# A change to a kernel

A Trainium2 kernel in raw Bass. Each change is traced through the code before it is run; then its result is given, and at the end why.

## The inputs

The reference program's inputs, by name, type and shape:

~~~text
L0_attn_x: float32 [8, 512, 128]
L0_attn_P_q: float32 [16, 128, 64]
L0_attn_P_k: float32 [16, 128, 64]
L0_attn_P_v: float32 [16, 128, 64]
L0_attn_P_o: float32 [16, 128, 64]
L0_ffn_Wqkv: float32 [6, 128, 3072]
L0_ffn_q_scale: float32 [6, 64]
L0_ffn_k_scale: float32 [6, 64]
L0_ffn_Wo: float32 [6, 1024, 128]
L0_ffn_ln_g: float32 [6, 128]
L0_ffn_ln_b: float32 [6, 128]
L0_ffn_W1: float32 [6, 128, 682]
L0_ffn_b1: float32 [6, 682]
L0_ffn_W2: float32 [6, 341, 128]
L0_ffn_b2: float32 [6, 128]
~~~

## The kernel

This version passes the check below. Parts that the changes do not touch are left out, as marked.

~~~python
from contextlib import ExitStack
import numpy as np
import concourse.bass as bass
from concourse import mybir
F32 = mybir.dt.float32
F32R = mybir.dt.float32r
BF16 = mybir.dt.bfloat16
ALU = mybir.AluOpType
ACT = mybir.ActivationFunctionType
AX = mybir.AxisListType
NB = 8
T = 512
D = 128
P = 128
MT = T // P
H = 16
DH = 64
DEPTH = 6
WIN = 32
# ... lines 20 to 24 left out
XC = WIN + T
DI = int(D * 4 * 2 / 3)
FCH = [(o, min(P, DI - o)) for o in range(0, DI, P)]
NF = len(FCH)
# ... lines 29 to 31 left out
def ge(engine, sem, count):
    if isinstance(count, int) and count <= 0:
        return
    engine.wait_ge(sem, count)
# ... lines 36 to 39 left out
        self.batch = b + c // STEPS
# ... lines 41 to 43 left out
def at(b, j, lag):
    c = j - lag
    if isinstance(b, int) and not 0 <= b * STEPS + c < NB * STEPS:
        return None
    return At(b, c)
def every_step(engine, step, drain):
    for b in range(2):
        for j in range(STEPS):
            step(b, j, b)
    with engine.Fori(1, NB // 2) as i:
        for odd in range(2):
            for j in range(STEPS):
# ... lines 56 to 61 stand in the diff
def first_attention(nc, dram, X, ident, banks):
    with ExitStack() as ctx:
        sb = lambda name, shape, dt=F32: ctx.enter_context(nc.sbuf_tensor("f_" + name, shape, dt))
        sem = lambda name: ctx.enter_context(nc.semaphore("f_" + name))
        pq_sb, pk_sb = sb("pq_sb", [DH, H * D]), sb("pk_sb", [DH, H * D])
        pv_sb = sb("pv_sb", [P, H * DH])
        po_sb = sb("po_sb", [P, 8, D])
        mh, ml = sb("mh", [P, H, D], F32R), sb("ml", [P, H, D], F32R)
        pvh, pvl = sb("pvh", [P, H * DH], F32R), sb("pvl", [P, H * DH], F32R)
        x_cur = sb("x_cur", [P, T])
        xh, xl = sb("xh", [P, 2, T], F32R), sb("xl", [P, 2, T], F32R)
        yh, yl = sb("yh", [P, 2, T], F32R), sb("yl", [P, 2, T], F32R)
# ... lines 74 to 82 left out
        xn = sb("xn", [P, T])
        st, ag = sb("st", [P, MT, 6]), sb("ag", [P, MT, 2])
        ve, rstd, mhalf = sb("ve", [P, MT]), sb("rstd", [P, MT]), sb("mhalf", [P, MT])
        p_y, p_s, p_v, p_t, p_z = banks[0], banks[1:5], banks[5], banks[6], banks[7]
        loaded, m_made, w_hi, w_lo, masks_made = (sem(n) for n in ("loaded", "m_made", "w_hi", "w_lo", "masks_made"))
# ... lines 88 to 91 left out
        v_ready, v_out, o_ready, ot_ready, ot_out, z_ready = (sem(n) for n in ("v_ready", "v_out", "o_ready", "ot_ready", "ot_out", "z_ready"))
        sum_ready, stats_ready, aggr_ready, var_ready, rstd_ready, x_out = (sem(n) for n in ("sum_ready", "stats_ready", "aggr_ready", "var_ready", "rstd_ready", "x_out"))
        half_set = sem("half_set")
        with nc.Block() as block:
            @block.sync
            def _(sp):
                for dst, src in ((X[:, :].rearrange("p (n d) -> p n d", d=D), dram["x"]), (pq_sb[:, :], dram["pqt"]),
                                 (pk_sb[:, :], dram["pkt"]), (pv_sb[:, :], dram["pv"]),
                                 (po_sb[:, :, :], dram["po"]), (mask_f[:, :], dram["causal"])):
                    sp.dma_start(dst, src).then_inc(loaded, 16)
                sp.wait_ge(loaded, 96)
                with sp.Fori(1, NB) as b:
                    sp.wait_ge(xt_ready, b)
                    sp.dma_start(x_cur[:, :], tokens(X, b)).then_inc(xc_ready, 16)
                sp.wait_ge(xt_ready, NB)
                sp.dma_start(x_cur[:, :], tokens(X, NB - 1)).then_inc(xc_ready, 16)
            @block.tensor
            def _(pe):
# ... lines 110 to 115 left out
                def transpose_x(b):
                    ge(pe, xc_ready, b * 16)
                    x = X if isinstance(b, int) and b == 0 else x_cur
                    for i in range(MT):
                        ins = pe.transpose(p_t[:, i * P:(i + 1) * P], x[:, i * P:(i + 1) * P], ident[:, :])
                    ins.then_inc(xt_ready, 1)
                transpose_x(0)
                pe.wait_ge(w_lo, 5)
                pe.wait_ge(masks_made, 2)
                def step(b, j, odd):
                    a = at(b, j, 0)
                    def next_x():
# ... lines 128 to 143 left out
                    def projected():
                        if a:
# ... lines 146 to 150 left out
                            pe.matmul(p_y[:, :], mh[:, a.pos, :], xl[:, odd, :], start=False, stop=True).then_inc(y_ready, 1)
                    def values():
                        if a and j >= 8:
                            i, half = divmod(j - 8, 2)
# ... lines 155 to 158 left out
                            pe.matmul(p_v[:, :], xh[:, odd, q], pvl[:, c], start=False, stop=True).then_inc(v_ready, 1)
                    def out_projection():
                        o = at(b, j, STEPS)
                        if o and 5 <= j < 13:
                            i, half = divmod(j - 5, 2)
# ... lines 164 to 184 left out
            def _(act):
# ... lines 186 to 191 left out
                def high_x(b, odd):
                    act.wait_ge(xt_ready, b + 1)
                    act.activation(xh[:, odd, :], p_t[:, :], ACT.Copy).then_inc(xh_ready, 1)
                high_x(0, 0)
                def step(b, j, odd):
                    a = at(b, j, 0)
                    if a and j == F_XT:
                        high_x(b + 1, 1 - odd)
                    def high_y():
                        if a:
                            act.wait_ge(y_ready, a.k + 1)
                            ge(act, logits_ready, (a.k - 1) * MT)
                            act.activation(yh[:, a.par, :], p_y[:, :], ACT.Copy).then_inc(yh_ready, 1)
                    def exps():
                        s = at(b, j, F_LOGITS)
                        if s:
                            for i in range(MT):
                                act.wait_ge(max_ready, s.k * MT + i + 1)
                                ge(act, diag_ready, (s.k - 2) * MT + i + 1)
                                if i == 0:
                                    ge(act, rec_ready, s.k - 3)
                                w = (i + 1) * P
                                act.activation(E[:, s.par, i, 0:w], p_s[i][:, 0:w], ACT.Exp, bias=negmax[:, s.par, i:i + 1],
                                               accum_out=esum[:, s.pos % 4, i:i + 1]).then_inc(exp_ready, 1)
                    def values():
                        if a and j >= 8:
                            i, half = divmod(j - 8, 2)
                            act.wait_ge(v_ready, b * 8 + j - 7)
                            ge(act, o_ready, (b - 1) * 8 + j - 7)
                            act.activation(V[:, i, half * T:half * T + T], p_v[:, :], ACT.Copy).then_inc(v_out, 1)
                    def transposed():
                        o = at(b, j, STEPS)
                        if o and 4 <= j < 12:
                            act.wait_ge(ot_ready, o.batch * 8 + j - 3)
                            ge(act, z_ready, o.batch * 8 + j - 5)
                            act.activation(OT[:, j % 2, :, :], p_t[:, :].rearrange("p (c t) -> p c t", c=4),
                                           ACT.Copy).then_inc(ot_out, 1)
                    for stage in (high_y, exps, transposed, values):
                        stage()
                every_step(act, step, STEPS)
            @block.gpsimd
            def _(pool):
                pool.memset(mhalf[:, :], -0.5).then_inc(half_set, 1)
                pool.wait_ge(half_set, 1)
                def step(b, j, odd):
                    o = at(b, j, STEPS)
                    if o and 3 <= j < 11:
                        i, half = divmod(j - 3, 2)
                        pool.wait_ge(v_out, o.batch * 8 + j - 2)
                        pool.wait_ge(all_ready, o.batch + 1)
                        ge(pool, ot_ready, o.batch * 8 + j - 4)
                        heads = prob_all[:, i, 8 * half:8 * half + 8].unsqueeze(2).to_broadcast([P, 8, DH])
                        pool.tensor_tensor(O[:, half, :].rearrange("p (h f) -> p h f", f=DH),
                                           V[:, i, half * T:half * T + T].rearrange("p (h f) -> p h f", f=DH),
                                           heads, ALU.mult).then_inc(o_ready, 1)
                    if o and j == 13:
                        pool.wait_ge(var_ready, o.batch + 1)
                        pool.tensor_tensor(rstd[:, :], ve[:, :], mhalf[:, :], ALU.pow).then_inc(rstd_ready, 1)
                every_step(pool, step, STEPS)
            @block.vector
            def _(dve):
# ... lines 253 to 262 left out
                def low_x(b, odd):
                    dve.wait_ge(xh_ready, b + 1)
                    dve.tensor_tensor(xl[:, odd, :], p_t[:, :], xh[:, odd, :].bitcast(F32), ALU.subtract).then_inc(xl_ready, 1)
                low_x(0, 0)
                def step(b, j, odd):
# ... lines 268 to 270 left out
                    def low_y():
                        if a:
                            dve.wait_ge(yh_ready, a.k + 1)
                            dve.tensor_tensor(yl[:, a.par, :], p_y[:, :], yh[:, a.par, :].bitcast(F32),
                                              ALU.subtract).then_inc(yl_ready, 1)
                    def diagonals():
                        g = at(b, j, F_DIAGONAL)
                        if g:
                            for i in range(MT):
# ... lines 280 to 283 left out
                                dve.scalar_tensor_tensor(diag_only[:, i, :], E[:, g.par, i, i * P:(i + 1) * P], 1.0, ident[:, :], ALU.mult,
                                                         ALU.mult, accum_out=ediag[:, g.par, i:i + 1]).then_inc(diag_ready, 1)
                    def maxima():
# ... lines 287 to 294 left out
                    def probs():
                        r = at(b, j, F_PROB)
                        if r:
# ... lines 298 to 300 left out
                            dve.tensor_tensor(prob[:, :, r.pos], ediag[:, r.par, :], erec[:, r.par, :],
                                              ALU.mult).then_inc(prob_ready, 1)
# ... lines 303 to 306 left out
                    def norms():
                        o = at(b, j, STEPS)
                        if o and j == 13:
                            dve.wait_ge(z_ready, (o.batch + 1) * 8)
                            ge(dve, x_out, o.batch)
                            dve.tensor_tensor(xn[:, :], tokens(X, o.batch), p_z[:, :], ALU.add).then_inc(sum_ready, 1)
                            dve.wait_ge(sum_ready, o.batch + 1)
# ... lines 314 to 319 left out
def statistics(dve, x, st, ag, ve, stats_ready, aggr_ready, var_ready, n):
    for i in range(MT):
        ins = dve.bn_stats(st[:, i, :], x[:, i * D:(i + 1) * D])
    ins.then_inc(stats_ready, 1)
    dve.wait_ge(stats_ready, n + 1)
    dve.memset(ve[:, :], 0.0)
    for i in range(MT):
        ins = dve.bn_aggr(ag[:, i, :], st[:, i, :])
    ins.then_inc(aggr_ready, 1)
    dve.wait_ge(aggr_ready, n + 1)
    dve.tensor_scalar(ve[:, :], ag[:, :, 1], LN_EPS, None, ALU.add).then_inc(var_ready, 1)
def normalise(dve, x, ag, rstd, rstd_ready, out, done, n):
    dve.wait_ge(rstd_ready, n + 1)
    for i in range(MT):
        ins = dve.tensor_scalar(out[:, i * D:(i + 1) * D], x[:, i * D:(i + 1) * D], ag[:, i, 0:1], rstd[:, i:i + 1],
                                ALU.subtract, ALU.mult)
    ins.then_inc(done, 1)
class Weights:
    def __init__(self, nc, ctx):
        sb = lambda name, shape: ctx.enter_context(nc.sbuf_tensor(name, shape, F32))
# ... lines 340 to 342 left out
        self.w1 = sb("w_w1", [P, 2 * DI])
        self.w2 = sb("w_w2", [P, NF, D])
        self.cols = sb("w_cols", [P, 2 + 2 * NF])
# ... lines 346 to 352 left out
XT_STEP = 5
LAG_R, LAG_A, LAG_T, LAG_S, LAG_E, LAG_PT, LAG_O, LAG_Y = 1, 2, 3, 7, 8, 10, 11, 15
def attention_buffers(nc, ctx):
    made = {}
    def sb(name, shape, dt=F32):
        made[name] = ctx.enter_context(nc.sbuf_tensor("a_" + name, shape, dt))
    for n in ("wh", "wl"):
        sb(n, [P, G, 3 * CQ], F32R)
    for n in ("tabs_c", "tabs_s", "rot_c", "rot_s"):
        sb(n, [P, MT, 2, DH])
    sb("masks_f", [P, 2, 4 * KW])
    sb("masks", [P, 2, 4 * KW], F32R)
# ... lines 365 to 372 stand in the diff
    for n in ("ssq", "ssqc", "rn"):
        sb(n, [P, 2, 2 * HG])
    for n in ("qn", "u", "v", "r"):
        sb(n, [P, 2, 2 * CQ])
    sb("QT", [P, 2, 2, WP, P])
    sb("KT", [P, 2, 2, XC])
    sb("V", [KW, G, WP, CQ])
# ... lines 380 to 386 left out
def attention_constants(nc, dram, ctx, A, ident):
    sem = lambda name: ctx.enter_context(nc.semaphore("c_" + name))
    loaded, zeroed, made = sem("loaded"), sem("zeroed"), sem("made")
    with nc.Block() as block:
        @block.sync
        def _(sp):
            for dst, src in ((A["tabs_c"][:, :, :, :], "rot_cos"), (A["tabs_s"][:, :, :, :], "rot_sin"),
                             (A["masks_f"][:, :, :], "windows")):
                sp.dma_start(dst, dram[src]).then_inc(loaded, 16)
        @block.gpsimd
        def _(pool):
            pool.memset(A["minus_half"][:, :], -0.5).then_inc(zeroed, 1)
            pool.memset(A["QT"][:, :, :, :, :], 0.0).then_inc(zeroed, 1)
            pool.memset(A["KT"][:, :, :, 0:WIN], 0.0).then_inc(zeroed, 1)
            pool.wait_ge(zeroed, 3)
        @block.vector
# ... lines 403 to 412 stand in the diff
            act.activation(A["wh"][:, g, :], w.qkv[:, g, :], ACT.Copy).then_inc(S["aw_hi"], 1)
        if dve:
            dve.wait_ge(S["aw_hi"], g + 1)
            dve.tensor_tensor(A["wl"][:, g, :], w.qkv[:, g, :], A["wh"][:, g, :].bitcast(F32), ALU.subtract)
    if dve and groups[1] == G:
        rot_c, rot_s, tabs_c, tabs_s = A["rot_c"], A["rot_s"], A["tabs_c"], A["tabs_s"]
        dve.tensor_tensor(rot_c[:, :, :, :].rearrange("p m s f -> p m (s f)"),
                          tabs_c[:, :, :, :].rearrange("p m s f -> p m (s f)"),
                          w.scales[:, :, :].rearrange("p s f -> p (s f)").unsqueeze(1).to_broadcast([P, MT, 2 * DH]),
                          ALU.mult)
        swap = lambda x: x.rearrange("p s (h f) -> p s h f", h=2)
        for m in range(MT):
            dve.tensor_tensor(swap(rot_s[:, m, :, :]), swap(tabs_s[:, m, :, :]), swap(w.scales[:, :, :])[:, :, ::-1, :],
                              ALU.mult)
# ... lines 427 to 455 stand in the diff
                def next_x():
                    if a and j == XT_STEP:
                        ge(pe, S["v_out"], a.k)
                        transpose_x(b + 1)
                def project():
                    if a:
                        if j == 0:
                            pe.wait_ge(S["xl"], b + 1)
                        ge(pe, S["sq"], a.k - 1)
                        ge(pe, S["qn"], a.k - 1)
                        m, g = slice(WIN + a.m * P, WIN + (a.m + 1) * P), a.g
                        pe.matmul(p_qk[a.par][:, :], xh[:, odd, m], wh[:, g, 0:2 * CQ], start=True, stop=False)
                        pe.matmul(p_qk[a.par][:, :], xl[:, odd, m], wh[:, g, 0:2 * CQ], start=False, stop=False)
                        pe.matmul(p_qk[a.par][:, :], xh[:, odd, m], wl[:, g, 0:2 * CQ], start=False, stop=True).then_inc(S["qk"], 1)
                def values():
                    if a:
# ... lines 472 to 478 stand in the diff
                            to = p_v[0:WIN if n else P, n * CQ:(n + 1) * CQ]
                            pe.matmul(to, xh[:, odd, m], wh[:, g, c], start=True, stop=False)
                            pe.matmul(to, xl[:, odd, m], wh[:, g, c], start=False, stop=False)
                            ins = pe.matmul(to, xh[:, odd, m], wl[:, g, c], start=False, stop=True)
                        ins.then_inc(S["v"], 1)
                def outputs():
                    o = at(b, j, LAG_O)
                    if o:
                        pe.wait_ge(S["pt_out"], o.k + 1)
                        pe.wait_ge(S["v_out"], o.k - o.m + 4)
                        ge(pe, S["o_out"], o.k)
                        hp, half = divmod(o.m, 2)
# ... lines 491 to 494 left out
                def output_projection():
                    y = at(b, j, LAG_Y)
                    if y:
                        pe.wait_ge(S["o_out"], y.k - y.m + 4)
# ... lines 499 to 506 left out
                def transpose_probs():
                    t = at(b, j, LAG_PT)
                    if t:
                        pe.wait_ge(S["pn"], t.k + 1)
# ... lines 511 to 513 left out
                        ins.then_inc(S["pt"], 1)
# ... lines 515 to 523 left out
                def logits():
                    s = at(b, j, LAG_S)
                    if s:
                        pe.wait_ge(S["k_out"], s.k - s.m + 4)
                        pe.wait_ge(S["q_out"], s.k - s.m + 4)
                        ge(pe, S["exp"], s.k)
                        hp, half = divmod(s.m, 2)
                        pe.matmul(p_s[:, 0:4 * KW], ident_r[:, :], masks[:, int(half > 0), :], start=True, stop=True)
                        for n in range(4):
                            first = 64 * (4 * half + n)
                            ins = pe.matmul(p_s[:, n * KW:(n + 1) * KW], QT[:, s.gpar, hp, 4 * half + n, :],
                                            KT[:, s.gpar, hp, first:first + KW], start=False, stop=True,
                                            skip_group_check=True)
                        ins.then_inc(S["logits"], 1)
                for stage in (project, next_x, outputs, transpose_probs, transpose_qk, values, logits, output_projection):
                    stage()
            transpose_x(0)
# ... lines 541 to 559 stand in the diff
                        act.wait_ge(S["v"], v_.k + 1)
                        ge(act, S["o"], v_.k - v_.m - 12)
                        pair = 2 * v_.m
                        act.activation(V[:, v_.g, pair, :], p_v[0:KW, 0:CQ], ACT.Copy)
                        if v_.m:
                            act.activation(V[64:KW, v_.g, pair - 1, :], p_v[0:WIN, 0:CQ], ACT.Copy)
                        if v_.m == MT - 1:
                            act.activation(V[64:KW, v_.g, pair + 1, :], p_v[0:WIN, CQ:], ACT.Copy)
                        act.activation(V[0:64, v_.g, pair + 1, :], p_v[64:P, 0:CQ], ACT.Copy).then_inc(S["v_out"], 1)
                def squares():
                    if a:
                        act.wait_ge(S["qk"], a.k + 1)
                        ge(act, S["summed"], a.k)
                        act.activation(sq[:, :], p_qk[a.par][:, :], ACT.Square).then_inc(S["sq"], 1)
                def exps():
                    s = at(b, j, LAG_E)
                    if s:
                        act.wait_ge(S["max"], s.k + 1)
                        ge(act, S["pn"], s.k - 1)
                        for n in range(4):
                            ins = act.activation(E[:, s.par, n, :], p_s[:, n * KW:(n + 1) * KW], ACT.Exp,
                                                 bias=negmax[:, s.par, n:n + 1], accum_out=esum[:, s.par, n:n + 1])
                        ins.then_inc(S["exp"], 1)
                def outputs():
                    o = at(b, j, LAG_O)
                    if o:
                        act.wait_ge(S["o"], o.k + 1)
                        ge(act, S["y"], o.k - o.m - 4)
                        hp, half = divmod(o.m, 2)
# ... lines 589 to 593 left out
                        ins.then_inc(S["o_out"], 1)
                def probs():
                    t = at(b, j, LAG_PT)
                    if t:
                        act.wait_ge(S["pt"], t.k + 1)
                        ge(act, S["o"], t.k - 1)
                        act.activation(PT[:, t.par, :, :], p_p[0:KW, :].rearrange("p (n q) -> p n q", n=4),
                                       ACT.Copy).then_inc(S["pt_out"], 1)
                def keys():
                    t = at(b, j, LAG_T)
                    if t:
# ... lines 605 to 607 left out
                        act.activation(KT[:, t.gpar, :, c:c + P], p_t[:, 2 * P:].rearrange("p (h t) -> p h t", h=2),
                                       ACT.Copy).then_inc(S["k_out"], 1)
# ... lines 610 to 613 left out
        def _(pool):
            def step(b, j, odd):
                def rotate():
                    a = at(b, j, LAG_R)
                    if a:
                        pool.wait_ge(S["qn"], a.k + 1)
                        ge(pool, S["r"], a.k - 1)
                        view = lambda x: x[:, a.par, :].rearrange("p (s h f) -> p s h f", s=2, h=HG)
                        tab = rot_c[:, a.m, :, :].unsqueeze(2).to_broadcast([P, 2, HG, DH])
                        pool.tensor_tensor(view(u), view(qn), tab, ALU.mult).then_inc(S["u"], 1)
                def power():
                    a = at(b, j, 0)
                    if a:
                        pool.wait_ge(S["red"], a.k + 1)
                        ge(pool, S["qn"], a.k - 1)
                        pool.tensor_tensor(rn[:, a.par, :], ssqc[:, a.par, :], minus_half[:, :], ALU.pow).then_inc(S["rn"], 1)
                def probs():
                    s = at(b, j, LAG_E)
                    if s:
                        pool.wait_ge(S["rec"], s.k + 1)
                        ge(pool, S["pt"], s.k - 1)
                        pool.tensor_tensor(PN[:, s.par, :, :], E[:, s.par, :, :],
                                           erec[:, s.par, :].unsqueeze(2).to_broadcast([P, 4, KW]),
                                           ALU.mult).then_inc(S["pn"], 1)
                for stage in (rotate, power, probs):
                    stage()
# ... lines 640 to 658 stand in the diff
                        dve.wait_ge(S["logits"], s.k + 1)
                        ge(dve, S["exp"], s.k - 1)
                        dve.tensor_reduce(negmax[:, s.par, :], p_s[:, 0:4 * KW].rearrange("p (n k) -> p n k", n=4), AX.X,
                                          ALU.max, negate=True).then_inc(S["max"], 1)
                def add():
                    c = at(b, j, LAG_A)
                    if c:
# ... lines 666 to 668 left out
                        dve.tensor_tensor(r[:, c.par, :], u[:, c.par, :], v[:, c.par, :], ALU.add).then_inc(S["r"], 1)
                def units():
                    c = at(b, j, LAG_R)
                    if c:
                        dve.wait_ge(S["rn"], c.k + 1)
# ... lines 674 to 676 left out
                        dve.tensor_tensor(heads(qn[:, c.par, :]), heads(p_qk[c.par][:, :]),
                                          rn[:, c.par, :].unsqueeze(2).to_broadcast([P, 2 * HG, DH]),
                                          ALU.mult).then_inc(S["qn"], 1)
                def sines():
                    c = at(b, j, LAG_R)
                    if c:
                        dve.wait_ge(S["qn"], c.k + 1)
# ... lines 684 to 687 left out
                        dve.tensor_tensor(halves(v[:, c.par, :]), halves(qn[:, c.par, :])[:, :, :, ::-1, :], tab,
                                          ALU.mult).then_inc(S["v_rot"], 1)
                def norms():
                    if a:
                        dve.wait_ge(S["sq"], a.k + 1)
                        ge(dve, S["red"], a.k - 1)
                        dve.tensor_reduce(ssq[:, a.par, :], sq[:, :].rearrange("p (h f) -> p h f", f=DH), AX.X,
                                          ALU.add).then_inc(S["summed"], 1)
                        dve.wait_ge(S["summed"], a.k + 1)
                        ge(dve, S["rn"], a.k - 1)
                        dve.tensor_scalar(ssqc[:, a.par, :], ssq[:, a.par, :], 1e-24, None, ALU.max).then_inc(S["red"], 1)
                def queries():
                    t = at(b, j, LAG_T)
                    if t:
                        dve.wait_ge(S["k_out"], t.k + 1)
# ... lines 703 to 707 left out
                        ins.then_inc(S["q_out"], 1)
                def reciprocals():
                    s = at(b, j, LAG_E)
                    if s:
                        dve.wait_ge(S["exp"], s.k + 1)
                        ge(dve, S["pn"], s.k - 1)
                        dve.reciprocal(erec[:, s.par, :], esum[:, s.par, :]).then_inc(S["rec"], 1)
                def residual():
                    y = at(b, j, LAG_Y)
# ... lines 717 to 726 stand in the diff
    return made, list(made.values())
def clear(nc, sems):
    for s in sems:
        nc.sync.sem_clear(s)
    nc.all_engine_barrier()
def feed_forward(nc, dram, X, ident, banks, A, w, layer, S):
# ... lines 733 to 800 stand in the diff
                        pe.wait_ge(S["h"], b * NF + c + 1)
                        for i in range(MT):
# ... lines 803 to 845 stand in the diff
                    for c, (o, n) in enumerate(FCH):
                        dve.wait_ge(S["up"], b * 2 * NF + 2 * c + 2)
# ... lines 848 to 883 stand in the diff
        sb = lambda name, shape: ctx.enter_context(nc.sbuf_tensor("n_" + name, shape, F32))
        sem = lambda name: ctx.enter_context(nc.semaphore("n_" + name))
        y, x0 = sb("y", [P, NB, T]), sb("x0", [P, NB, T])
        x0_loaded, sum_ready = sem("x0_loaded"), sem("sum_ready")
        st, ag = sb("st", [P, NB, MT, 6]), sb("ag", [P, NB, MT, 2])
        ve, rstd, minus_half = sb("ve", [P, NB, MT]), sb("rstd", [P, NB, MT]), sb("minus_half", [P, MT])
        stats_ready, aggr_ready, var_ready, rstd_ready, y_ready, half_set, stored = (
            sem(n) for n in ("stats_ready", "aggr_ready", "var_ready", "rstd_ready", "y_ready", "half_set", "stored"))
        with nc.Block() as block:
            @block.vector
            def _(dve):
                for b in range(NB + 1):
                    if b < NB:
                        dve.wait_ge(x0_loaded, 16)
                        dve.tensor_tensor(X[:, b * T:(b + 1) * T], X[:, b * T:(b + 1) * T], x0[:, b, :],
                                          ALU.add).then_inc(sum_ready, 1)
# ... lines 900 to 904 left out
            def _(pool):
                pool.memset(minus_half[:, :], -0.5).then_inc(half_set, 1)
                pool.wait_ge(half_set, 1)
                for b in range(NB):
                    pool.wait_ge(var_ready, b + 1)
                    pool.tensor_tensor(rstd[:, b, :], ve[:, b, :], minus_half[:, :], ALU.pow).then_inc(rstd_ready, 1)
            @block.sync
            def _(sp):
                sp.dma_start(x0[:, :, :], X0.rearrange("p (b t) -> p b t", b=NB)).then_inc(x0_loaded, 16)
                for b in range(NB):
                    sp.wait_ge(y_ready, b + 1)
                    sp.dma_start(out[:, b * MT:(b + 1) * MT, :], y[:, b, :].rearrange("p (n d) -> p n d", d=D)).then_inc(stored, 16)
                sp.wait_ge(stored, 16 * NB)
def build(nc, dram, out):
    with ExitStack() as ctx:
        X = ctx.enter_context(nc.sbuf_tensor("X", [P, NB * T], F32))
        ident = ctx.enter_context(nc.sbuf_tensor("ident", [P, P], F32))
        banks = [ctx.enter_context(nc.psum_tensor(f"bank{i}", [P, 512], F32)) for i in range(8)]
        X0 = nc.dram_tensor("x0_kept", (P, NB * T), F32).ap()
        ident_loaded = ctx.enter_context(nc.semaphore("ident_loaded"))
        with nc.Block() as block:
            @block.sync
            def _(sp):
                sp.dma_start(ident[:, :], dram["ident"]).then_inc(ident_loaded, 16)
                sp.wait_ge(ident_loaded, 16)
        first_attention(nc, dram, X, ident, banks)
        with ExitStack() as inner:
            w = Weights(nc, inner)
            A = attention_buffers(nc, inner)
            attention_constants(nc, dram, inner, A, ident)
            SA, sa = semaphores(nc, inner, "a_", ATTENTION_SEMS)
            SF, sf = semaphores(nc, inner, "d_", FEED_FORWARD_SEMS)
            kept = inner.enter_context(nc.semaphore("kept"))
            with nc.Block() as block:
                @block.sync
                def _(sp):
                    for dst, src in w.attention_loads(dram, DEPTH - 1) + ((w.out[:, :, :], dram["wo"][DEPTH - 1]),):
                        sp.dma_start(dst, src).then_inc(SF["weights"], 16)
                    sp.dma_start(X0, X[:, :]).then_inc(kept, 16)
                    sp.wait_ge(kept, 16)
                @block.scalar
                def _(act):
                    act.wait_ge(SF["weights"], 48)
                    split_attention_weights(A, w, SF, (0, G), act=act)
                @block.vector
                def _(dve):
                    dve.wait_ge(SF["weights"], 48)
# ... lines 952 to 959 left out
def tables():
# ... lines 961 to 965 left out
    half = np.arange(0, DH, 2, dtype=f)
# ... lines 967 to 970 left out
    scale = base[None] ** ((t - f(T // 2)) / f(WIN // 2))[:, None]
    scale = np.concatenate([scale] * 2, 1)
# ... lines 973 to 977 left out
def kernel(**inputs):
# ... lines 979 to 983 left out
    wo = x[f + "Wo"].reshape(DEPTH, 8, P, D).transpose(0, 2, 1, 3)
# ... lines 985 to 987 left out
    cols = np.zeros((DEPTH, P, 2 + 2 * NF), np.float32)
# ... lines 989 to 1004 left out
    dram = {n[3:]: nc.dram_tensor(n, a.shape, F32, kind="ExternalInput").ap() for n, a in arrays.items()}
# ... lines 1006 to 1010 left out
~~~

## The check

Each version is built for the chip and then run in the instruction-level simulator with its race detector on. The run must end, and the outputs must be finite and agree with the reference within bounds. A version can fail by a data race, a semaphore race, a deadlock, NaN or inf, wrong values, a read of memory that it has not written, or a refusal by the build. The simulator fills memory that was never written with NaN and refuses most reads of bytes that still belong to an earlier tile.

## Change 1, to the kernel above

~~~diff
--- before.py
+++ after.py
@@ -56,6 +56,12 @@
                 step(i * 2 + odd, j, odd)
     for j in range(drain):
         step(NB, j, 0)
+def shifted_loads(sp, x_sh, X, batch, done):
+    src, dst = tokens(X, batch).rearrange("p (m d) -> p m d", d=D), x_sh.rearrange("p (m d) -> p m d", d=D)
+    half = D // 2
+    sp.dma_start(dst[:, :, 0:half], src[:, :, 0:half]).then_inc(done, 16)
+    sp.dma_start(dst[1:P, :, half:D], src[0:P - 1, :, half:D]).then_inc(done, 16)
+    sp.dma_start(dst[0:1, 1:MT, half:D], src[P - 1:P, 0:MT - 1, half:D]).then_inc(done, 16)
 def tokens(X, batch):
     return X[:, batch * T:(batch + 1) * T] if isinstance(batch, int) else X[:, bass.ts(batch, T)]
 F_XT, F_LOGITS, F_DIAGONAL, F_PROB = 14, 1, 2, 2
@@ -365,8 +371,7 @@
     sb("ident_r", [P, P], F32R)
     sb("minus_half", [P, 2 * HG])
     sb("first_exp", [P, 1])
-    sb("x_cur", [P, T])
-    sb("xs", [P, T])
+    sb("x_sh", [P, 2, T])
     for n in ("xh", "xl"):
         sb(n, [P, 2, XC], F32R)
     sb("sq", [P, 2 * CQ])
@@ -403,10 +408,12 @@
         def _(dve):
             for n in ("xh", "xl"):
                 dve.memset(A[n][:, :, 0:WIN + 2].bitcast(F32), 0.0).then_inc(made, 1)
+            for i in range(2):
+                dve.memset(A["x_sh"][0:1, i, 0:D], 0.0).then_inc(made, 1)
             dve.tensor_copy(A["ident_r"][:, :], ident[:, :]).then_inc(made, 1)
             dve.wait_ge(loaded, 48)
             dve.tensor_copy(A["masks"][:, :, :], A["masks_f"][:, :, :]).then_inc(made, 1)
-            dve.wait_ge(made, 4)
+            dve.wait_ge(made, 6)
 def split_attention_weights(A, w, S, groups, act=None, dve=None):
     for g in range(*groups):
         if act:
@@ -427,29 +434,29 @@
 def windowed_attention(nc, X, ident, banks, A, w, dram, layer, S):
     wh, wl, rot_c, rot_s, masks, ident_r, minus_half = (
         A[n] for n in ("wh", "wl", "rot_c", "rot_s", "masks", "ident_r", "minus_half"))
-    x_cur, xs, xh, xl, sq, ssq, ssqc, rn, qn, u, v, r = (
-        A[n] for n in ("x_cur", "xs", "xh", "xl", "sq", "ssq", "ssqc", "rn", "qn", "u", "v", "r"))
+    x_sh, xh, xl, sq, ssq, ssqc, rn, qn, u, v, r = (
+        A[n] for n in ("x_sh", "xh", "xl", "sq", "ssq", "ssqc", "rn", "qn", "u", "v", "r"))
     QT, KT, V, E, PN, negmax, esum, erec, PT, OT = (
         A[n] for n in ("QT", "KT", "V", "E", "PN", "negmax", "esum", "erec", "PT", "OT"))
     p_qk, p_v, p_t, p_s, p_p, p_o, p_y = banks[0:2], banks[2], banks[3], banks[4], banks[5], banks[6], banks[7]
     with nc.Block() as block:
         @block.sync
         def _(sp):
+            shifted_loads(sp, x_sh[:, 0, :], X, 0, S["xc"])
             for dst, src in w.feed_forward_loads(dram, layer) + w.attention_loads(dram, layer):
                 sp.dma_start(dst, src).then_inc(S["weights"], 16)
             with sp.Fori(1, NB) as b:
                 sp.wait_ge(S["xt"], b)
-                sp.dma_start(x_cur[:, :], tokens(X, b)).then_inc(S["xc"], 16)
+                shifted_loads(sp, x_sh[:, 0, :], X, b, S["xc"])
             sp.wait_ge(S["xt"], NB)
-            sp.dma_start(x_cur[:, :], tokens(X, NB - 1)).then_inc(S["xc"], 16)
+            shifted_loads(sp, x_sh[:, 0, :], X, NB - 1, S["xc"])
             sp.wait_ge(S["weights"], 96)
         @block.tensor
         def _(pe):
             def transpose_x(b):
-                ge(pe, S["xc"], b * 16)
-                x = X if isinstance(b, int) and b == 0 else x_cur
+                pe.wait_ge(S["xc"], (b + 1) * 48)
                 for i in range(MT):
-                    ins = pe.transpose(p_v[:, i * P:(i + 1) * P], x[:, i * P:(i + 1) * P], ident[:, :])
+                    ins = pe.transpose(p_v[:, i * P:(i + 1) * P], x_sh[:, 0, i * P:(i + 1) * P], ident[:, :])
                 ins.then_inc(S["xt"], 1)
             def step(b, j, odd):
                 a = at(b, j, 0)
@@ -472,7 +479,7 @@
                         g = a.g
                         ge(pe, S["v_out"], a.k)
                         if j in (0, XT_STEP):
-                            pe.wait_ge(S["xs"], b + 1 + (j > 0))
+                            pe.wait_ge(S["xl"], b + 1 + (j > 0))
                         c = slice(2 * CQ, 3 * CQ)
                         for n in range(1 + (a.m == MT - 1)):
                             m = slice((a.m + n) * P, (a.m + n) * P + (WIN if n else P))
@@ -541,19 +548,16 @@
             every_step(pe, step, LAG_Y + 1)
         @block.scalar
         def _(act):
-            def shift_x(b):
+            def high_x(b, odd):
                 act.wait_ge(S["xt"], b + 1)
-                ge(act, S["xl"], b)
-                act.activation(xs[0:64, :], p_v[0:64, :], ACT.Copy)
-                act.activation(xs[64:P, 1:T], p_v[64:P, 0:T - 1], ACT.Copy).then_inc(S["xs"], 1)
+                act.activation(xh[:, odd, WIN:XC], p_v[:, :], ACT.Copy).then_inc(S["xh"], 1)
             act.activation(A["first_exp"][:, :], minus_half[:, 0:1], ACT.Exp)
-            act.wait_ge(S["x_pad"], 1)
-            shift_x(0)
+            high_x(0, 0)
             def step(b, j, odd):
                 a = at(b, j, 0)
                 def next_x():
                     if a and j == XT_STEP:
-                        shift_x(b + 1)
+                        high_x(b + 1, 1 - odd)
                 def values():
                     v_ = at(b, j, 1)
                     if v_:
@@ -640,19 +644,16 @@
             every_step(pool, step, LAG_Y + 1)
         @block.vector
         def _(dve):
-            def split_x(b, odd):
-                dve.wait_ge(S["xs"], b + 1)
-                dve.tensor_copy(xh[:, odd, WIN:XC], xs[:, :]).then_inc(S["xh"], 1)
+            def low_x(b, odd):
                 dve.wait_ge(S["xh"], b + 1)
-                dve.tensor_tensor(xl[:, odd, WIN:XC], xs[:, :], xh[:, odd, WIN:XC].bitcast(F32),
+                dve.tensor_tensor(xl[:, odd, WIN:XC], p_v[:, :], xh[:, odd, WIN:XC].bitcast(F32),
                                   ALU.subtract).then_inc(S["xl"], 1)
-            dve.memset(xs[:, 0:1], 0.0).then_inc(S["x_pad"], 1)
-            split_x(0, 0)
+            low_x(0, 0)
             def step(b, j, odd):
                 a = at(b, j, 0)
                 def next_x():
-                    if a and j == XT_STEP + 1:
-                        split_x(b + 1, 1 - odd)
+                    if a and j == XT_STEP:
+                        low_x(b + 1, 1 - odd)
                 def maxima():
                     s = at(b, j, LAG_E)
                     if s:
@@ -717,10 +718,10 @@
                     if y and y.pos == STEPS - 1:
                         dve.wait_ge(S["y"], y.k + 1)
                         dve.tensor_tensor(tokens(X, y.batch), tokens(X, y.batch), p_y[:, :], ALU.add).then_inc(S["x_out"], 1)
-                for stage in (maxima, add, units, sines, reciprocals, norms, queries, next_x, residual):
+                for stage in (maxima, add, units, next_x, sines, reciprocals, norms, queries, residual):
                     stage()
             every_step(dve, step, LAG_Y + 1)
-ATTENTION_SEMS = ("x_pad xs xc weights xt xh xl k_out q_out pt_out v_out o_out o y pn pt exp "
+ATTENTION_SEMS = ("xc weights xt xh xl k_out q_out pt_out v_out o_out o y pn pt exp "
                   "logits r qkt sq qn qk v max red u rec rn v_rot summed x_out").split()
 def semaphores(nc, ctx, prefix, names):
     made = {n: ctx.enter_context(nc.semaphore(prefix + n)) for n in names}
@@ -733,68 +734,56 @@
     with ExitStack() as ctx:
         sb = lambda name, shape, dt=F32: ctx.enter_context(nc.sbuf_tensor("d_" + name, shape, dt))
         w1h, w1l = sb("w1h", [P, 2 * DI], F32R), sb("w1l", [P, 2 * DI], F32R)
+        bias = sb("bias", [P, 2 * NF])
         minus_half = sb("minus_half", [P, MT])
-        x_cur, y = A["x_cur"], A["sq"]
-        xs, xn = A["v"][:, 0, :], A["r"][:, 0, :]
-        st, ag = sb("st", [P, MT, 6]), sb("ag", [P, MT, 2])
-        ve, rstd = sb("ve", [P, MT]), sb("rstd", [P, MT])
-        xt, xh, xl = sb("xt", [P, T]), sb("xh", [P, T], F32R), sb("xl", [P, T], F32R)
+        x_sh, y, xn = A["x_sh"], A["sq"], A["r"]
+        st, ag = sb("st", [P, 2, MT, 6]), sb("ag", [P, 2, MT, 2])
+        ve, rstd = sb("ve", [P, 2, MT]), sb("rstd", [P, 2, MT])
+        xh, xl = sb("xh", [P, 2, T], F32R), sb("xl", [P, 2, T], F32R)
         gate, h = sb("gate", [P, NF, T]), sb("h", [P, NF, T])
-        p_x, p_n, p_h, p_y = banks[0], banks[1], banks[2:6], banks[7]
-        p_r = banks[6]
-        def every_batch(engine, step):
-            for n in range(4):
-                step(n)
-            with engine.Fori(4, NB) as n:
-                step(n)
-            for n in range(NB, NB + 3):
+        p_b, p_x, p_h, p_y = banks[0], banks[1:3], banks[3:7], banks[7]
+        def every_batch(step):
+            for n in range(NB + 2):
                 step(n)
         def run_stages(n, stages):
             for stage, lag in stages:
-                if not isinstance(n, int) or 0 <= n - lag < NB:
+                if 0 <= n - lag < NB:
                     stage(n - lag)
         with nc.Block() as block:
             @block.sync
             def _(sp):
-                sp.dma_start(w.out[:, :, :], dram["wo"][layer]).then_inc(S["weights"], 16)
-                with sp.Fori(1, NB) as b:
-                    sp.wait_ge(S["xt"], b)
-                    sp.dma_start(x_cur[:, :], tokens(X, b)).then_inc(S["xc"], 16)
+                for b in range(NB):
+                    ge(sp, S["normed"], b - 1)
+                    shifted_loads(sp, x_sh[:, b % 2, :], X, b, S[f"xc{b % 2}"])
+                    if b == 1:
+                        sp.dma_start(w.out[:, :, :], dram["wo"][layer]).then_inc(S["weights"], 16)
                 sp.wait_ge(S["weights"], 16)
             @block.tensor
             def _(pe):
-                def transpose_x(b):
-                    ge(pe, S["xc"], b * 16)
-                    ge(pe, S["xs"], b)
-                    x = X if isinstance(b, int) and b == 0 else x_cur
+                def biases():
+                    for c, (o, n) in enumerate(FCH):
+                        for part in range(2):
+                            col, k = slice(DI * (1 - part) + o, DI * (1 - part) + o + n), 2 * c + part
+                            ins = pe.matmul(p_b[0:n, k:k + 1], w.w1[:, col], w.cols[:, 1:2], start=True, stop=True)
+                    ins.then_inc(S["shift"], 1)
+                def turn(b):
+                    pe.wait_ge(S["normed"], b + 1)
+                    ge(pe, S["xl"], b - 1)
                     for i in range(MT):
-                        ins = pe.transpose(p_x[:, i * P:(i + 1) * P], x[:, i * P:(i + 1) * P], ident[:, :])
-                    ins.then_inc(S["xt"], 1)
-                def back(b):
-                    pe.wait_ge(S["xs"], b + 1)
-                    ge(pe, S["normed"], b)
-                    for i in range(MT):
-                        ins = pe.transpose(p_n[:, i * P:(i + 1) * P], xs[:, i * P:(i + 1) * P], ident[:, :])
-                    ins.then_inc(S["back"], 1)
-                def again(b):
-                    pe.wait_ge(S["normed"], b + 1)
-                    ge(pe, S["affine"], b)
-                    for i in range(MT):
-                        ins = pe.transpose(p_r[:, i * P:(i + 1) * P], xn[:, i * P:(i + 1) * P], ident[:, :])
+                        ins = pe.transpose(p_x[b % 2][:, i * P:(i + 1) * P], xn[:, b % 2, i * P:(i + 1) * P], ident[:, :])
                     ins.then_inc(S["again"], 1)
                 def up(b):
                     pe.wait_ge(S["xl"], b + 1)
-                    if isinstance(b, int) and b == 0:
+                    if b == 0:
                         pe.wait_ge(S["w_lo"], 1)
                     for c, (o, n) in enumerate(FCH):
                         for part in range(2):
                             bank = p_h[2 * (c % 2) + part]
-                            if c >= 2:
-                                pe.wait_ge(S["h"] if part else S["gate"], NF * b + c - 1)
+                            ge(pe, S["h"] if part else S["gate"], NF * b + c - 1)
                             col = slice(DI * (1 - part) + o, DI * (1 - part) + o + n)
-                            pe.matmul(bank[0:n, :], w1h[:, col], xh[:, :], start=True, stop=False)
-                            pe.matmul(bank[0:n, :], w1l[:, col], xh[:, :], start=False, stop=False)
-                            pe.matmul(bank[0:n, :], w1h[:, col], xl[:, :], start=False, stop=True).then_inc(S["up"], 1)
+                            pe.matmul(bank[0:n, :], w1h[:, col], xh[:, b % 2, :], start=True, stop=False)
+                            pe.matmul(bank[0:n, :], w1l[:, col], xh[:, b % 2, :], start=False, stop=False)
+                            pe.matmul(bank[0:n, :], w1h[:, col], xl[:, b % 2, :], start=False, stop=True).then_inc(S["up"], 1)
                 def down(b):
                     ge(pe, S["x_out"], b)
                     for c, (o, n) in enumerate(FCH):
@@ -803,43 +792,36 @@
                             ins = pe.matmul(p_y[:, i * P:(i + 1) * P], h[0:n, c, i * P:(i + 1) * P], w.w2[0:n, c, :],
                                             start=(c + i == 0), stop=(c == NF - 1), skip_group_check=True)
                     ins.then_inc(S["down"], 1)
+                biases()
                 def step(n):
-                    run_stages(n, ((transpose_x, 0), (up, 3), (back, 1), (again, 2), (down, 3)))
-                every_batch(pe, step)
+                    run_stages(n, ((turn, 0), (up, 1), (down, 1)))
+                every_batch(step)
             @block.scalar
             def _(act):
-                def shift(b):
-                    act.wait_ge(S["xt"], b + 1)
-                    ge(act, S["back"], b)
-                    act.activation(xs[0:64, :], p_x[0:64, :], ACT.Copy)
-                    act.activation(xs[64:P, 1:T], p_x[64:P, 0:T - 1], ACT.Copy).then_inc(S["xs"], 1)
+                def high(b):
+                    act.wait_ge(S["again"], b + 1)
+                    ge(act, S["up"], (b - 1) * 2 * NF)
+                    act.activation(xh[:, b % 2, :], p_x[b % 2][:, :], ACT.Copy).then_inc(S["xh"], 1)
                 def gates(b):
                     for c, (o, n) in enumerate(FCH):
                         act.wait_ge(S["up"], b * 2 * NF + 2 * c + 1)
+                        ge(act, S["h"], (b - 1) * NF + c + 1)
                         act.activation(gate[0:n, c, :], p_h[2 * (c % 2)][0:n, :], ACT.Gelu,
-                                       bias=w.cols[0:n, 2 + 2 * c:3 + 2 * c]).then_inc(S["gate"], 1)
-                def affine(b):
-                    act.wait_ge(S["again"], b + 1)
-                    ge(act, S["xl"], b)
-                    act.activation(xt[:, :], p_r[:, :], ACT.Identity, scale=w.cols[:, 0:1],
-                                   bias=w.cols[:, 1:2]).then_inc(S["affine"], 1)
+                                       bias=bias[0:n, 2 * c:2 * c + 1]).then_inc(S["gate"], 1)
                 def step(n):
-                    run_stages(n, ((gates, 3), (affine, 2), (shift, 0)))
-                    if isinstance(n, int) and n < 2:
+                    run_stages(n, ((high, 0), (gates, 1)))
+                    if n < 2:
                         split_attention_weights(A, w, S, (2 * n, 2 * n + 2), act=act)
-                act.activation(w1h[:, :], w.w1[:, :], ACT.Copy).then_inc(S["w_hi"], 1)
-                act.wait_ge(S["pads"], 1)
-                every_batch(act, step)
+                act.activation(w1h[:, :], w.w1[:, :], ACT.Copy, scale=w.cols[:, 0:1]).then_inc(S["w_hi"], 1)
+                act.wait_ge(S["biased"], 2)
+                every_batch(step)
             @block.gpsimd
             def _(pool):
                 pool.memset(minus_half[:, :], -0.5).then_inc(S["const_made"], 1)
                 pool.wait_ge(S["const_made"], 1)
-                def power(b):
+                for b in range(NB):
                     pool.wait_ge(S["var"], b + 1)
-                    pool.tensor_tensor(rstd[:, :], ve[:, :], minus_half[:, :], ALU.pow).then_inc(S["rstd"], 1)
-                power(0)
-                with pool.Fori(1, NB) as b:
-                    power(b)
+                    pool.tensor_tensor(rstd[:, b % 2, :], ve[:, b % 2, :], minus_half[:, :], ALU.pow).then_inc(S["rstd"], 1)
             @block.vector
             def _(dve):
                 def products(b):
@@ -848,36 +830,42 @@
                         dve.wait_ge(S["gate"], b * NF + c + 1)
                         ge(dve, S["down"], b)
                         dve.scalar_tensor_tensor(h[0:n, c, :], p_h[2 * (c % 2) + 1][0:n, :],
-                                                 w.cols[0:n, 3 + 2 * c:4 + 2 * c], gate[0:n, c, :], ALU.add,
+                                                 bias[0:n, 2 * c + 1:2 * c + 2], gate[0:n, c, :], ALU.add,
                                                  ALU.mult).then_inc(S["h"], 1)
                 def stats(b):
-                    dve.wait_ge(S["back"], b + 1)
-                    ge(dve, S["normed"], b)
-                    statistics(dve, p_n, st, ag, ve, S["stats"], S["aggr"], S["var"], b)
-                def split(b):
-                    dve.wait_ge(S["affine"], b + 1)
-                    ge(dve, S["up"], b * 2 * NF)
-                    dve.tensor_copy(xh[:, :], xt[:, :]).then_inc(S["xh"], 1)
+                    dve.wait_ge(S[f"xc{b % 2}"], 48 * (b // 2 + 1))
+                    i = b % 2
+                    statistics(dve, x_sh[:, i, :], st[:, i], ag[:, i], ve[:, i], S["stats"], S["aggr"], S["var"], b)
+                def norm(b):
+                    ge(dve, S["again"], b - 1)
+                    i = b % 2
+                    normalise(dve, x_sh[:, i, :], ag[:, i], rstd[:, i], S["rstd"], xn[:, i, :], S["normed"], b)
+                def low(b):
                     dve.wait_ge(S["xh"], b + 1)
-                    dve.tensor_tensor(xl[:, :], xt[:, :], xh[:, :].bitcast(F32), ALU.subtract).then_inc(S["xl"], 1)
+                    ge(dve, S["up"], (b - 1) * 2 * NF)
+                    dve.tensor_tensor(xl[:, b % 2, :], p_x[b % 2][:, :], xh[:, b % 2, :].bitcast(F32),
+                                      ALU.subtract).then_inc(S["xl"], 1)
                 def residual(b):
                     dve.wait_ge(S["down"], b + 1)
                     dve.tensor_tensor(y[:, :].rearrange("p (i d) -> p i d", d=D), p_y[:, :].rearrange("p (i d) -> p i d", d=D),
                                       w.b2[:, :].unsqueeze(1).to_broadcast([P, MT, D]), ALU.add).then_inc(S["x_out"], 1)
                     dve.wait_ge(S["x_out"], b + 1)
                     dve.tensor_tensor(tokens(X, b), tokens(X, b), y[:, :], ALU.add).then_inc(S["x_added"], 1)
-                def norm(b):
-                    ge(dve, S["again"], b)
-                    normalise(dve, p_n, ag, rstd, S["rstd"], xn[:, :], S["normed"], b)
                 def step(n):
-                    run_stages(n, ((products, 3), (stats, 1), (split, 2), (residual, 3), (norm, 1)))
-                    if isinstance(n, int) and n < 4:
+                    run_stages(n, ((norm, 0), (low, 0), (stats, -1), (products, 1), (residual, 1)))
+                    if n < 4:
                         split_attention_weights(A, w, S, (n, n + 1), dve=dve)
-                dve.memset(xs[:, 0:1], 0.0).then_inc(S["pads"], 1)
+                stats(0)
                 dve.wait_ge(S["w_hi"], 1)
-                dve.tensor_tensor(w1l[:, :], w.w1[:, :], w1h[:, :].bitcast(F32), ALU.subtract).then_inc(S["w_lo"], 1)
-                every_batch(dve, step)
-FEED_FORWARD_SEMS = ("aw_hi weights xc xt xs back normed again affine xl xh gate h up down w_hi w_lo pads const_made var rstd "
+                dve.scalar_tensor_tensor(w1l[:, :], w.w1[:, :], w.cols[:, 0:1], w1h[:, :].bitcast(F32), ALU.mult,
+                                         ALU.subtract).then_inc(S["w_lo"], 1)
+                dve.wait_ge(S["shift"], 1)
+                for rows, cols in ((P, slice(0, 2 * NF - 2)), (FCH[-1][1], slice(2 * NF - 2, 2 * NF))):
+                    dve.tensor_tensor(bias[0:rows, cols], w.cols[0:rows, 2 + cols.start:2 + cols.stop], p_b[0:rows, cols],
+                                      ALU.add).then_inc(S["biased"], 1)
+                dve.wait_ge(S["biased"], 2)
+                every_batch(step)
+FEED_FORWARD_SEMS = ("aw_hi weights xc0 xc1 normed again xl xh gate h up down w_hi w_lo shift biased const_made var rstd "
                      "stats aggr x_out x_added").split()
 def last_norm(nc, X, X0, out):
     with ExitStack() as ctx:
~~~

### Trace

1. Hunks in diff order.
- `shifted_loads`: three DMAs, +48 on one semaphore.
- Buffers: `x_cur`, `xs` become `x_sh` [P,2,T].
- Constants: two zero memsets of `x_sh[0:1, i, 0:D]`; `made` wait 4 to 6.
- Windowed sync/PE: loads into `x_sh[:, 0, :]`, `xc` waits (b+1)*48, transpose into `p_v`.
- Windowed values: wait `xl`, not `xs`.
- Windowed ACT/DVE: `high_x`, `low_x` read `p_v`; DVE stages reordered; `x_pad`, `xs` gone.
- Feed-forward: scale folded into `w1h`/`w1l`, shift into `bias` through bank 0; `p_x` banks 1-2, `p_h` 3-6, `p_y` 7; `xn`, `st`, `ag`, `ve`, `rstd`, `xh`, `xl` doubled; unrolled loop of 10 steps; semaphores `xc0 xc1 shift biased` added.

2. Does the DMA shift equal the old one? Token t = m*128+p. Old: features 64..127 took token t-1, token 0 zero. New: `dst[1:P]` takes `src[0:P-1]`, partition 0 of m=1..3 takes partition 127 of m=0..2. That leaves [0, m=0, 64:128], zeroed once per slot by the memset and touched by no DMA. The three destinations are disjoint, and partitions are reached only through dim 0. `made` reaches 2+2+1+1 = 6.

3. Windowed `xc`. Load 0 gives 48; `transpose_x(0)` waits 48. Load b follows `xt >= b`, hence the transposes that read load b-1. The middle trip b=4 gives 240, and `transpose_x(4)` waits 240. Last: `transpose_x(8)` waits 432; loads number 1+7+1 = 9, giving 432. Three DMAs share a semaphore, yet each wait asks for the full sum with no later load in flight, so the filling of one DMA's count by another that the Trainium skill's DMA page warns of cannot arise. The repeated load of batch 7 completes before the PE passes `transpose_x(8)`, and the batch-7 residual needs later PE work, so X is ordered.

4. Windowed `p_v`. PE writes it after `v_out >= a.k`; ACT copies after `xt`; DVE subtracts after `xh`; PE `values` overwrites after `xl >= b+1+(j>0)`. ACT and DVE reads are serial. Slot `1-odd` of `xh`/`xl` was last read by batch b-1 matmuls, issued before these transposes; the tensor-engine page of the Trainium skill says matmuls complete in program order, so `xt` covers them. `low_x(b-1)` on the same slot was covered by `xl` waited on by PE.

5. Does the earlier `next_x` on DVE form a cycle at j=5? Ahead of it are `maxima` (needs logits of lag 8, PE did lag 7 a step before), `add` (lag 2) and `units` (lag 1, `rn` from the previous `red`). `low_x` needs ACT, which may stand at `exps`, needing `max` from the first DVE stage, or `squares`, needing `summed >= a.k` from the previous step. PE ahead of `values` needs `r` of lag 3 and `pn` of lag 10, from earlier steps. No printed edge points to a DVE stage behind `next_x`. ACT's stage order and a few waits are left out.

6. Weight algebra. Old input was gamma*xn+beta. New `w1h+w1l` equals gamma*w1: `scalar_tensor_tensor` forms w1*gamma - w1h. `biases` forms w1^T*beta. DI=341, chunks 128,128,85, NF=3. k=2c+part; part 0 takes columns DI+o, the gate half as before. Bias columns 0:4 use all 128 rows, 4:6 use 85 rows, exactly the rows written. Later `start=True` clears bits, not data, so earlier columns survive. `bias` is complete at `biased` 2, awaited by both readers.

7. Operand rules. ACT Copy with a per-partition `scale`: the skill gives scale as immediate or pointer for ACTIVATE. The builder's treatment of Copy with that form is not printed, so no fault is established. `p_b` is the sole PSUM tensor input in the bias add. `w.cols` was loaded before the windowed block's `weights` wait of 96 ended.

8. Feed-forward x slots. Loads 0 and 1 go out at once on separate semaphores. Load 2 waits `normed >= 1`, load 7 waits 6: the previous user of the slot is normalised. `stats(b)` waits 48*(b//2+1): 48,48,96,96,...,192,192. That wait also puts the `st`, `ag`, `ve` rewrite behind normalisation b-2. Pool's `rstd` write follows `var`, so it follows normalise(b-2) too. Residual(b) writes X only after load b was consumed.

9. `xn`, `p_x`, `xh`, `xl`. norm(2) waits `again >= 1`; turn(2) waits `xl >= 1`; high(2) and low(2) wait `up >= 6`, all matmuls of batch 0. For b=7 the counts are 6, 6 and 36, each naming batch 5, the same slot. low(0)'s read of `xh` slot 0 precedes high(2) through turn(2)'s `xl` wait.

10. Suspicion: `up` waits NF*b+c-1. For b=1, c=0 that is 2, but pair 0 was last used by chunk 2 of batch 0 and needs 3. The PE stage order is `up(0)`, `down(0)`, then `up(1)`; `down(0)` waits `h` at c+1 for c=0..2, thus 3, and each product waited for its gate. That missing unit is supplied by `S["h"], b * NF + c + 1`. For c=2, count 3b+1 is chunk 0, correct. `gate` reuse waits `h >= (b-1)*3+c+1`, correct; `h` reuse waits `down >= b`.

11. First trips for a cycle. DVE stats(0), `w_hi`, `shift` (PE `biases` waits for nothing), then `biased` frees ACT. n=0: norm(0), turn(0), high(0), low(0), stats(1), split 0 with ACT's groups 0,1. n=1: norm(1), turn(1), high(1), low(1), stats(2) with load 2 after `normed` 1, then up(0)/gates(0)/products(0)/down(0)/residual(0). n=2: split 2 needs `aw_hi` 3, from ACT n=1 after gates(0). n=8: up(7), down(7), products(7), residual(7). n=9 is empty. Pool runs 0..7 by `var`.

12. Space, printed shapes plus shapes inferred from use (CQ=256, G=4, KW=96, OT [P,2,2,T]): X and ident 16896; weights about 21704; attention buffers about 147268; feed-forward 5456+8192+12288+360 = 26296. Sum about 212164, and about 212300 with small tensors rounded to 32 bytes, against about 212,800. It fits by roughly 500 bytes, though several declarations are left out.

13. Names. `x_pad`, `xs`, `back`, `affine`, `pads` have no printed user left. `xn = A["r"]` and `y = A["sq"]` have shapes [P,2,512] and [P,512], as indexed.

14. Weighing. No fault stands on the printed lines. The riskiest new access is the reuse of `p_h` pair 0 at c=0, closed by `down`'s wait on `h`. Residual doubt lies in the tight SBUF total and builder handling of Copy with pointer scale. The forecast is that the version will pass.

Verdict before the run: it passes the check (chance of passing: 81 in 100).

### Result

The version passed the check. It also gave the right result on a Trainium2 chip.

## Why change 1 passed

A near version failed with a semaphore race:

~~~text
SemaphoreRace: DVE (I-14861) waits for semaphore $168 d_xc >= 48, which can be met by SP (I-14325) (incremented it to 16), SP (I-14326) (incremented it to 32), SP (I-14327) (incremented it to 48) and also by SP (I-14328) (incremented it to 64), SP (I-14329) (incremented it to 80), SP (I-14330) (incremented it to 96): on hardware the wait may pass after either.
~~~

From that version to this one:

~~~diff
--- before.py
+++ after.py
@@ -755,5 +755,5 @@
                 for b in range(NB):
                     ge(sp, S["normed"], b - 1)
-                    shifted_loads(sp, x_sh[:, b % 2, :], X, b, S["xc"])
+                    shifted_loads(sp, x_sh[:, b % 2, :], X, b, S[f"xc{b % 2}"])
                     if b == 1:
                         sp.dma_start(w.out[:, :, :], dram["wo"][layer]).then_inc(S["weights"], 16)
@@ -834,5 +834,5 @@
                                                  ALU.mult).then_inc(S["h"], 1)
                 def stats(b):
-                    dve.wait_ge(S["xc"], 48 * (b + 1))
+                    dve.wait_ge(S[f"xc{b % 2}"], 48 * (b // 2 + 1))
                     i = b % 2
                     statistics(dve, x_sh[:, i, :], st[:, i], ag[:, i], ve[:, i], S["stats"], S["aggr"], S["var"], b)
@@ -866,5 +866,5 @@
                 dve.wait_ge(S["biased"], 2)
                 every_batch(step)
-FEED_FORWARD_SEMS = ("aw_hi weights xc normed again xl xh gate h up down w_hi w_lo shift biased const_made var rstd "
+FEED_FORWARD_SEMS = ("aw_hi weights xc0 xc1 normed again xl xh gate h up down w_hi w_lo shift biased const_made var rstd "
                      "stats aggr x_out x_added").split()
 def last_norm(nc, X, X0, out):
~~~

The change could most easily have broken at the feed-forward prefetch. `ge(sp, S["normed"], b - 1)` waits for nothing at b = 0 and b = 1, so six DMAs are in flight at once, three for each `x_sh` slot.

The near version put all six on `S["xc"]`, with `stats(0)` waiting for 48. Its message names exactly this: `d_xc >= 48` can be met by the SP increments to 16, 32 and 48, and also by those to 64, 80 and 96. The rule comes from the message and from the DMA page of the Trainium skill: two loads in flight on one semaphore can fill each other's count, so each in-flight slot needs its own semaphore unless the wait asks for the sum of both loads. Batch 1's completions could have released `stats(0)` over unlanded data.

Here `S[f"xc{b % 2}"]` separates the slots, and `48 * (b // 2 + 1)` asks for 48, 96, 144 and 192 on each. Load 2, the next on `xc0`, waits for `normed` 1, which follows `stats(0)`'s wait for 48. Load 7 waits for 6, so batch 5, the previous user of `xc1`, is done. Each wait therefore asks for the sum of everything issued on its semaphore. The windowed block keeps one `xc` safely, because load b waits for `S["xt"]` to reach b.

The trace in hindsight. Step 8 decided it: loads 0 and 1 go out "on separate semaphores", the `stats` waits are 48, 48, 96, 96 up to 192, 192, and loads 2 and 7 wait for `normed` 1 and 6. Step 3 had stated the sharing rule. Step 14 named the `p_h` reuse as the riskiest access, while the near version's run points at the prefetch. Step 12's total rests on left-out declarations and inferred shapes, step 7's loading of `w.cols` on the left-out `feed_forward_loads`, and step 5 on left-out ACT and PE lines. The pass settles that the buffers fit and that the builder takes Copy with a pointer `scale`; the chip run gave the right result with both.

To carry over. When a load is double-buffered so that two batches' DMAs can be in flight, check that each slot has its own completion semaphore and that the next load's increments on that semaphore are ordered after the wait for the previous one, or after the increments which that wait counted.
